# A change to a kernel

A Trainium2 kernel in raw Bass. Each change is traced through the code before it is run; then its result is given, and at the end why.

## The inputs

From the reference program:

~~~python
kernel_name = 'mk_gnn_ffn_d4_gnn_r16_d9afd5'
~~~

The reference program's inputs, by name, type and shape:

~~~text
x: float32 [625, 512]
src: int32 [20000]
dst: int32 [20000]
edge_type_32: int32 [20000]
edge_weight: float32 [20000]
edge_weight1: float32 [20000, 1]
L0_gnn_weight: float32 [8, 512, 512]
L0_gnn_bias: float32 [512]
L0_ffn_Wg: float32 [512, 16]
L0_ffn_bg: float32 [16]
L0_ffn_We: float32 [16, 512, 512]
L0_ffn_be: float32 [16, 512]
L1_gnn_W_conv: float32 [512, 128]
L1_gnn_b_conv: float32 [128]
L1_gnn_W_lin: float32 [128, 512]
L1_gnn_b_lin: float32 [512]
L1_ffn_gate_weight: float32 [1, 512, 8]
L1_ffn_experts: float32 [8, 512, 512]
L2_gnn_bases: float32 [8, 512, 512]
L2_gnn_w_comp: float32 [32, 8]
L2_gnn_h_bias: float32 [512]
L2_ffn_W_ih: float32 [4, 2048, 512]
L2_ffn_W_hh: float32 [4, 2048, 512]
L2_ffn_b_ih: float32 [4, 2048]
L2_ffn_b_hh: float32 [4, 2048]
L2_ffn_W_sel: float32 [4, 1536]
L2_ffn_b_sel: float32 [4]
L3_gnn_W1: float32 [512, 1024]
L3_gnn_att_src1: float32 [4, 256]
L3_gnn_att_dst1: float32 [4, 256]
L3_gnn_b1: float32 [1024]
L3_gnn_W2: float32 [1024, 1024]
L3_gnn_att_src2: float32 [4, 256]
L3_gnn_att_dst2: float32 [4, 256]
L3_gnn_b2: float32 [1024]
L3_gnn_fcW: float32 [1024, 512]
L3_gnn_fcb: float32 [512]
L3_ffn_r_w1: float32 [512, 128]
L3_ffn_r_b1: float32 [128]
L3_ffn_r_w2: float32 [128, 3]
L3_ffn_r_b2: float32 [3]
L3_ffn_wq0: float32 [512, 512]
L3_ffn_wk0: float32 [512, 512]
L3_ffn_wv0: float32 [512, 512]
L3_ffn_wo0: float32 [512, 512]
L3_ffn_wq1: float32 [512, 512]
L3_ffn_wk1: float32 [512, 256]
L3_ffn_wv1: float32 [512, 256]
L3_ffn_wo1: float32 [512, 512]
L3_ffn_wq2: float32 [512, 512]
L3_ffn_wk2: float32 [512, 64]
L3_ffn_wv2: float32 [512, 64]
L3_ffn_wo2: float32 [512, 512]
~~~

## The kernel

This version passes the check below. Parts that the changes do not touch are left out, as marked.

~~~python
from contextlib import ExitStack
import concourse.bass as bass
from concourse import mybir
from concourse.alu_op_type import AluOpType as ALU
F32 = mybir.dt.float32
F16 = mybir.dt.float16
BF16 = mybir.dt.bfloat16
U32 = mybir.dt.uint32
I32 = mybir.dt.int32
ACT = mybir.ActivationFunctionType
X_AXIS = mybir.AxisListType.X
RMAX = bass.bass_isa.ReduceOp.absmax
N = 625
D = 512
R = 125
NT = N // R
KC = D // 128
E = 20000
# ... lines 19 to 25 stand in the diff
def allocate(nc, ctx, I):
    B = Buffers()
    B.I = I
    def sb(name, shape, dt):
        return ctx.enter_context(nc.sbuf_tensor(name, shape, dt))
    def sem(name):
        return ctx.enter_context(nc.semaphore(name))
    B.x = sb("x", [R, NT, D], F32)
    B.xn_full = sb("xn", [128, NT * D], F32)
    B.xn = B.xn_full[0:R, :].rearrange("p (j d) -> p j d", j=NT)
    B.xnT = sb("xnT", [128, KC * N], F32)
    B.ident = sb("ident", [128, 128], F32)
    B.iota_h = sb("iota_h", [R, N], F16)
    B.iota_f = sb("iota_f", [R, N], F32)
    B.ones = sb("ones", [128, 128], F32)
    B.zero = sb("zero", [128, 512], BF16)
    B.srci = sb("srci", [R, ET], I32)
    B.w = sb("w", [R, ET], F32)
    B.srcf = sb("srcf", [R, ET], F32)
    B.dstf = sb("dstf", [R, ET], F32)
    B.cnt = sb("cnt", [R, NT, N], F32)
    B.wdeg = sb("wdeg", [R, NT], F32)
    B.stats = sb("ln_stats_sb", [R, NT, 6], F32)
    B.mv = sb("ln_mv", [R, NT, 2], F32)
    B.var = sb("ln_var_sb", [R, NT], F32)
    B.root = sb("ln_root", [R, NT], F32)
    B.rstd = sb("ln_rstd_sb", [R, NT], F32)
    B.bank = [ctx.enter_context(nc.psum_tensor(f"bank{i}", [128, 512], F32)) for i in range(8)]
    B.ln_stats, B.ln_aggr, B.ln_rstd, B.ln_norm, B.ln_turn, B.ln_xnT, B.ln_var, B.ln_sqrt = [
        sem(n) for n in ("ln_stats", "ln_aggr", "ln_rstd", "ln_norm", "ln_turn", "ln_xnT", "ln_var", "ln_sqrt")]
    B.ln_calls = 0
    return B
def load_constants(nc, B):
    I = B.I
    with ExitStack() as ctx:
        loaded = ctx.enter_context(nc.semaphore("const_loaded"))
# ... lines 62 to 123 left out
def count_edges(nc, ctx, B):
    I = B.I
    def sb(name, shape, dt):
        return here.enter_context(nc.sbuf_tensor(name, shape, dt))
    def sem(name):
        return nc.alloc_semaphore(name)
    (loaded, cast, wsplit, hot_ready, hot_used, wcols, done) = [
        sem("cnt_" + n) for n in "loaded cast wsplit hot_ready hot_used wcols done".split()]
    evac = sem("cnt_evac")
    S = N + 3
    TAIL = S - 512
    with ExitStack() as here:
# ... lines 136 to 180 left out
        def _(pe):
            for i in range(7):
                nc.tensor.matmul(B.bank[i][0:R, :], B.zero[0:R, 0:R], B.zero[0:R, :], start=True, stop=False)
            def add(k, b):
# ... lines 185 to 196 left out
def chebyshev(nc, ctx, B):
    I = B.I
    K = I["L0_gnn_weight"].shape[0]
    def sb(name, shape, dt):
        return here.enter_context(nc.sbuf_tensor(name, shape, dt))
    def sem(name):
        return nc.alloc_semaphore(name)
# ... lines 204 to 207 left out
    w_loaded = (w_loaded0, w_loaded1)
    xnT = B.xnT[:].rearrange("p (c n) -> p c n", c=KC)
    with ExitStack() as here:
        wk = sb("cheb_w", [128, 2, KC, D], F32)
        bias = sb("cheb_bias", [1, D], F32)
# ... lines 213 to 323 left out
def route_expert(nc, ctx, B):
    I = B.I
    EX = I["L0_ffn_Wg"].shape[1]
    def sb(name, shape, dt):
        return here.enter_context(nc.sbuf_tensor(name, shape, dt))
    def sem(name):
        return nc.alloc_semaphore(name)
# ... lines 331 to 334 left out
    xnT = B.xnT[:].rearrange("p (c n) -> p c n", c=KC)
    with ExitStack() as here:
# ... lines 337 to 345 left out
        score = sb("route_score", [1, EX], F32)
        total_e = sb("route_total_e", [1, 1], F32)
        inv = sb("route_inv", [1, 1], F32)
        best = sb("route_best", [1, 8], F32)
        pick = sb("route_pick", [1, 8], U32)
        gate = sb("route_gate", [1, 1], F32)
        gates = sb("route_gates", [R, 1], F32)
# ... lines 353 to 411 left out
SLOTS = 16
LOT = 4
AHEAD = 2
def gcn(nc, ctx, B):
    I = B.I
    H = I["L1_gnn_W_conv"].shape[1]
    def sb(name, shape, dt):
        return here.enter_context(nc.sbuf_tensor(name, shape, dt))
    def sem(name):
        return nc.alloc_semaphore(name)
    (loaded, deg_step, root_done, rsqrt_step, h_done, h_scaled, h_stored, idx_kept, hot_ready,
     hot_used, agg_done, agg_kept, bias_ready, bias_done, out_done) = [sem("gcn_" + n) for n in (
         "loaded deg_step root_done rsqrt_step h_done h_scaled h_stored idx_kept hot_ready "
         "hot_used agg_done agg_kept bias_ready bias_done out_done").split()]
# ... lines 426 to 428 left out
    xnT = B.xnT[:].rearrange("p (c n) -> p c n", c=KC)
    with ExitStack() as here:
# ... lines 431 to 442 left out
        rows = sb("gcn_rows", [R, SLOTS, H], F32)
# ... lines 444 to 467 left out
        def _(dve):
# ... lines 469 to 489 left out
            with dve.Fori(0, ET // SLOTS) as g:
                for i in range(SLOTS):
                    k = g * SLOTS + i
                    dve.wait_ge(hot_used, k + 1)
                    if i % LOT == 0:
                        at = (i + AHEAD * LOT) % SLOTS
# ... lines 496 to 550 left out
def choose_experts(nc, ctx, B):
    I = B.I
    EX = I["L1_ffn_experts"].shape[0]
    ROUNDS = -(-(N // EX) // 8)
    SPARE = 8 * ROUNDS - N // EX
    def sb(name, shape, dt):
        return here.enter_context(nc.sbuf_tensor(name, shape, dt))
    def sem(name):
        return nc.alloc_semaphore(name)
# ... lines 560 to 563 left out
    w_loaded = (w_loaded0, w_loaded1)
    xnT = B.xnT[:].rearrange("p (c n) -> p c n", c=KC)
    with ExitStack() as here:
        wg = sb("choose_wg", [128, KC, EX], F32)
        we = sb("choose_we", [128, 2, KC, D], F32)
        gates = sb("choose_gates", [R, NT, EX], F32)
# ... lines 570 to 577 left out
        order = sb("choose_order", [R, NT, EX], F32)
# ... lines 579 to 687 left out
def relational(nc, ctx, B):
    with nc.sbuf_tensor("rel_largest", [128, L2_BASES + 2], F32) as largest:
        B.largest = largest
        relational_rows(nc, ctx, B)
        relational_sum(nc, ctx, B)
def relational_rows(nc, ctx, B):
    I = B.I
# ... lines 695 to 699 left out
    def sb(name, shape, dt):
        return here.enter_context(nc.sbuf_tensor(name, shape, dt))
    def sem(name):
        return nc.alloc_semaphore(name)
# ... lines 704 to 707 left out
    w_loaded = (w_loaded0, w_loaded1)
# ... lines 709 to 711 left out
    B.rel_h = nc.dram_tensor("rel_h", (N * NR, D), F32, kind="Internal").ap()
    xnT = B.xnT[:].rearrange("p (c n) -> p c n", c=KC)
# ... lines 714 to 834 left out
BUFS = 4
def relational_sum(nc, ctx, B):
    I = B.I
    NR = I["c_w_compT"].shape[1]
    NB = L2_BASES
    def sb(name, shape, dt):
        return here.enter_context(nc.sbuf_tensor(name, shape, dt))
    def sem(name):
        return nc.alloc_semaphore(name)
    (loaded, idx_step, max_step, max_all, scale_step, norm_ready, hi_ready, lo_ready, hot_ready, used, bias_done,
     done) = [sem("sum_" + n) for n in (
         "loaded idx_step max_step max_all scale_step norm_ready hi_ready lo_ready hot_ready used bias_done "
         "done").split()]
    gathered = [sem(f"sum_gathered{i}") for i in range(SLOTS)]
    idx_ready = [sem(f"sum_idx_ready{i}") for i in range(SLOTS // LOT)]
    with ExitStack() as here:
        et = sb("sum_et", [R, ET], I32)
        norm = sb("sum_norm", [R, ET], F32)
        bias = sb("sum_bias", [1, D], F32)
# ... lines 854 to 856 left out
        rows = sb("sum_rows", [R, SLOTS, D], F32)
        parts = sb("sum_parts", [R, BUFS, 2, D], F16)
# ... lines 859 to 865 left out
        scale, inv = bits[0:R, 0:1].bitcast(F32), bits[0:R, 1:2].bitcast(F32)
# ... lines 867 to 886 left out
        def _(dve):
# ... lines 888 to 923 left out
            with dve.Fori(0, ET // SLOTS) as g:
                for i in range(SLOTS):
                    k = dve.snap(g * SLOTS + i)
                    dve.wait_ge(used, k + 1)
                    if i % LOT == 0:
                        at = (i + AHEAD * LOT) % SLOTS
                        nc.vector.tensor_copy(idx[:, at:at + LOT], idx_all[:, bass.ds(k + AHEAD * LOT, LOT)]
                                              ).then_inc(idx_ready[at // LOT], 1)
                    nc.vector.tensor_scalar(hot[:, i % BUFS, :], B.iota_h[:], B.dstf[:, bass.ds(k, 1)], None,
                                            ALU.is_equal).then_inc(hot_ready, 1)
                    dve.wait_ge(hi_ready, k + 1)
                    nc.vector.scalar_tensor_tensor(out=parts[:, i % BUFS, 1, :], in0=rows[:, i, :],
                                                   scalar=norm[:, bass.ds(k, 1)], in1=parts[:, i % BUFS, 0, :],
                                                   op0=ALU.mult, op1=ALU.subtract).then_inc(lo_ready, 1)
            dve.wait_ge(bias_done, 1)
            for m in range(NT):
                nc.vector.tensor_tensor(B.x[:, m, :], B.x[:, m, :], B.bank[NT][0:R, :], ALU.add
                                        ).then_inc(scale_step, 1)
            for m in range(NT):
                dve.wait_ge(scale_step, 8 + m)
                dve.wait_ge(done, m + 1)
                nc.vector.scalar_tensor_tensor(out=B.x[:, m, :], in0=B.bank[m][0:R, :], scalar=inv, in1=B.x[:, m, :],
                                               op0=ALU.mult, op1=ALU.add)
        @block.scalar
        def _(act):
            act.wait_ge(norm_ready, 1)
            with act.Fori(0, ET // SLOTS) as g:
                for i in range(SLOTS):
# ... lines 952 to 957 left out
                    nc.scalar.activation(parts[:, i % BUFS, 0, :], rows[:, i, :], ACT.Copy,
                                         scale=norm[:, bass.ds(k, 1)]).then_inc(hi_ready, 1)
        @block.tensor
        def _(pe):
            pe.wait_ge(loaded, 48)
            nc.tensor.matmul(B.bank[NT][0:R, :], B.ones[0:1, 0:R], bias[:], start=True, stop=True
# ... lines 964 to 967 left out
            with pe.Fori(0, ET // SLOTS) as g:
                for i in range(SLOTS):
                    pe.wait_ge(lo_ready, g * SLOTS + i + 1)
                    pe.wait_ge(hot_ready, g * SLOTS + i + 1)
                    for m in range(NT):
                        for a in range(2):
                            last = nc.tensor.matmul(B.bank[m][0:R, :], hot[:, i % BUFS, m * R:(m + 1) * R],
                                                    parts[:, i % BUFS, a, :], start=False, stop=False)
                    last.then_inc(used, 1)
            for m in range(NT):
                nc.tensor.matmul(B.bank[m][0:R, :], B.zero[0:R, 0:R], B.zero[0:R, :], start=False, stop=True
                                 ).then_inc(done, 1)
# ... lines 980 to 1080 stand in the diff
                                            stop=(c == KC - 1))
            last.then_inc(lx_done, 1)
BLOCKS = CELLS * KC * 4
SHIFT = 2
def lstm(nc, ctx, B):
    lstm_inputs(nc, ctx, B)
    with ExitStack() as here:
        def sb(name, shape, dt):
            return here.enter_context(nc.sbuf_tensor("lstm_" + name, shape, dt))
# ... lines 1090 to 1095 stand in the diff
        split_weights(nc, ctx, B, L)
        lstm_steps(nc, ctx, B, L)
        add_hidden(nc, ctx, B, L)
def split_weights(nc, ctx, B, L):
    I = B.I
    def sb(name, shape, dt):
        return here.enter_context(nc.sbuf_tensor("split_" + name, shape, dt))
    def sem(name):
        return nc.alloc_semaphore("split_" + name)
    (s_loaded, max_step, max_all, scale_step, scale_ready, hi_ready, lo_ready) = [sem(n) for n in (
        "s_loaded max_step max_all scale_step scale_ready hi_ready lo_ready").split()]
    w_loaded = [sem(f"w_loaded{s}") for s in range(CELLS)]
    PER = BLOCKS // CELLS
    parts = L.raw[:].bitcast(F16).rearrange("p n (a k) -> p n a k", a=2)
    with ExitStack() as here:
        mx = sb("mx", [128, CELLS], F32)
# ... lines 1112 to 1117 left out
        scale = bits[:, 0:1].bitcast(F32)
        @block.sync
        def _(sp):
            for s in range(CELLS):
                sp.dma_start(L.raw[:, SHIFT + s * PER:SHIFT + (s + 1) * PER, :], I["c_w_hh"][s]
                             ).then_inc(w_loaded[s], 16)
            sp.dma_start(L.lx, B.lx.rearrange("(a t) s -> a (t s)", a=1)).then_inc(s_loaded, 16)
            sp.dma_start(L.wsel[:], I["c_w_sel_state"]).then_inc(s_loaded, 16)
            sp.wait_ge(s_loaded, 32)
        @block.vector
        def _(dve):
            for s in range(CELLS):
                dve.wait_ge(w_loaded[s], 16)
                nc.vector.tensor_reduce(mx[:, s:s + 1], L.raw[:, SHIFT + s * PER:SHIFT + (s + 1) * PER, :].rearrange(
                    "p n k -> p (n k)"), X_AXIS, ALU.max, apply_absolute_value=True).then_inc(max_step, 1)
            dve.wait_ge(max_step, CELLS)
            nc.vector.tensor_reduce(mx1[:], mx[:], X_AXIS, ALU.max).then_inc(max_step, 1)
            dve.wait_ge(max_all, 1)
            nc.vector.tensor_scalar(expo[:], mxa[:].bitcast(I32), 23, None, ALU.logical_shift_right
                                    ).then_inc(scale_step, 1)
            dve.wait_ge(scale_step, 1)
            nc.vector.tensor_scalar(expo[:], expo[:], 32, None, ALU.max).then_inc(scale_step, 1)
            dve.wait_ge(scale_step, 2)
            nc.vector.tensor_scalar(code[:, 0:1], expo[:], -1.0, 268.0, ALU.mult, ALU.add).then_inc(scale_step, 1)
            nc.vector.tensor_scalar(code[:, 1:2], expo[:], -24.0, None, ALU.add).then_inc(scale_step, 1)
            dve.wait_ge(scale_step, 4)
# ... lines 1144 to 1149 stand in the diff
                                               in1=parts[:, n, 0, :], op0=ALU.mult, op1=ALU.subtract
                                               ).then_inc(lo_ready, 1)
        @block.gpsimd
        def _(pool):
            pool.wait_ge(max_step, CELLS + 1)
            nc.gpsimd.partition_all_reduce(mxa[:], mx1[:], 128, RMAX).then_inc(max_all, 1)
        @block.scalar
        def _(act):
            act.wait_ge(scale_ready, 1)
            for n in range(BLOCKS):
                if n >= SHIFT:
                    act.wait_ge(lo_ready, n - SHIFT + 1)
# ... lines 1162 to 1215 stand in the diff
                pool.wait_ge(h_ready, n)
                nc.gpsimd.tensor_copy(L.h[:, bass.ds(t * 4, 4)], state[:, 4:8]).then_inc(h_kept, 1)
            keep(0, 1)
            with pool.Fori(1, STEPS) as t:
                keep(t, t + 1)
# ... lines 1221 to 1235 stand in the diff
            with act.Fori(1, STEPS - 1) as t:
                activate(act.snap(t + 1))
# ... lines 1238 to 1278 stand in the diff
                    with pe.Else():
                        cell(1)
                with pe.Else():
                    with pe.If(s < 3):
# ... lines 1283 to 1308 stand in the diff
                dve.wait_ge(ig_ready, n)
                nc.vector.tensor_tensor(state[:, 0:4], fc[:], ig[:], ALU.add).then_inc(c_ready, 1)
            def weigh_h(n):
                dve.wait_ge(sig_o, n)
                nc.vector.tensor_tensor(h_weight[:], L.wsel[:, :, 4:8], act_out[:, 12:16].rearrange(
                    "p (a k) -> p a k", a=1).to_broadcast((128, CELLS, KC)), ALU.mult).then_inc(h_weight_ready, 1)
            def new_h(n):
                dve.wait_ge(tc_ready, n)
                nc.vector.scalar_tensor_tensor(out=state[:, 4:8], in0=act_out[:, 12:16], scalar=H_SCALE, in1=tc[:],
                                               op0=ALU.mult, op1=ALU.mult).then_inc(h_ready, 1)
                dve.wait_ge(h_ready, n)
                nc.vector.tensor_copy(h_parts[:, :, 0], state[:, 4:8]).then_inc(h_hi_ready, 1)
                dve.wait_ge(h_hi_ready, n)
                nc.vector.tensor_tensor(h_parts[:, :, 1], state[:, 4:8], h_parts[:, :, 0], ALU.subtract
                                        ).then_inc(h_lo_ready, 1)
            def choose(t):
                dve.wait_ge(init, 1)
                dve.wait_ge(score_done, t)
                nc.vector.max(top[:], score).then_inc(top_ready, 1)
                dve.wait_ge(init, 1)
                dve.wait_ge(top_ready, t)
# ... lines 1330 to 1370 stand in the diff
    with nc.Block() as block:
        @block.tensor
        def _(pe):
            for m in range(NT):
                for c in range(KC):
                    last = nc.tensor.transpose(B.bank[m][0:R, c * 128:(c + 1) * 128], h[:, m * R:(m + 1) * R, c],
                                               B.ident[:])
                last.then_inc(turned, 1)
        @block.vector
        def _(dve):
            for m in range(NT):
                dve.wait_ge(turned, m + 1)
                for c in range(KC):
                    x = B.x[:, m, :].rearrange("p (q c r) -> p q c r", q=4, c=KC)[:, :, c, :]
                    nc.vector.scalar_tensor_tensor(
                        out=x, in0=B.bank[m][0:R, c * 128:(c + 1) * 128].rearrange("p (q r) -> p q r", q=4),
                        scalar=1.0 / H_SCALE, in1=x, op0=ALU.mult, op1=ALU.add)
HEADS = 4
HID = 256
HH = HEADS * HID
def graph_attention(nc, ctx, B):
    I = B.I
    with ExitStack() as here:
        def sb(name, shape, dt):
            return here.enter_context(nc.sbuf_tensor(name, shape, dt))
# ... lines 1396 to 1402 left out
        xnT = B.xnT[:].rearrange("p (c n) -> p c n", c=KC)
        gat_layer(nc, ctx, B, G, 1, xnT, KC)
# ... lines 1405 to 1408 left out
def add_self_loops(nc, ctx, B, G):
    loaded, looped = [nc.alloc_semaphore("loops_" + n) for n in ("loaded", "looped")]
# ... lines 1411 to 1423 left out
def gat_layer(nc, ctx, B, G, layer, inT, kc):
    I = B.I
    def sb(name, shape, dt):
        return here.enter_context(nc.sbuf_tensor(f"gat{layer}_" + name, shape, dt))
    def sem(name):
        return nc.alloc_semaphore(f"gat{layer}_" + name)
# ... lines 1430 to 1433 left out
    with ExitStack() as here:
        w = sb("w", [128, kc, HH], F32)
        att = sb("att", [R, 2, HH], F32)
        bias = sb("bias", [R, HH], F32)
# ... lines 1438 to 1448 left out
        inv = sb("inv", [R, 4], F32)
        res = sb("res", [R, 2, HID], F32)
        block = here.enter_context(nc.Block())
        TILES = [(hd, m) for hd in range(HEADS) for m in range(NT)]
# ... lines 1453 to 1562 left out
        def _(dve):
# ... lines 1564 to 1600 left out
            def finish(i):
                hd, m = TILES[i]
                s = slice(i % 4, i % 4 + 1)
                dve.wait_ge(p_ready, i + 1)
                nc.vector.tensor_scalar(total[:, s], total[:, s], 1e-16, None, ALU.add).then_inc(step, 1)
                dve.wait_ge(step, 2 * NT + 2 * i + 1)
                nc.vector.reciprocal(inv[:, s], total[:, s]).then_inc(step, 1)
                dve.wait_ge(step, 2 * NT + 2 * i + 2)
                dve.wait_ge(out_done, i + 1)
                if i >= 2:
                    dve.wait_ge(kept, i - 1)
                nc.vector.scalar_tensor_tensor(out=res[:, i % 2, :], in0=B.bank[6 + i % 2][0:R, 0:HID],
                                               scalar=inv[:, s], in1=bias[:, hd * HID:(hd + 1) * HID],
                                               op0=ALU.mult, op1=ALU.add).then_inc(scaled, 1)
# ... lines 1615 to 1634 left out
def gat_turn(nc, ctx, B, G, layer):
    turned, kept_a, kept_v = [nc.alloc_semaphore(f"gat_turn{layer}_{n}")
# ... lines 1637 to 1660 left out
def gat_head(nc, ctx, B, G):
    I = B.I
    loaded, done = [nc.alloc_semaphore("fc_" + n) for n in ("loaded", "done")]
    C = HH // 128
    with ExitStack() as here:
        w = here.enter_context(nc.sbuf_tensor("fc_w", [128, C, D], F32))
        bias = here.enter_context(nc.sbuf_tensor("fc_bias", [1, D], F32))
# ... lines 1668 to 1686 left out
AH = 8
DK = D // AH
KV = (8, 4, 1)
def routed_attention(nc, ctx, B):
    I = B.I
    NK = len(KV)
    def sb(name, shape, dt):
        return here.enter_context(nc.sbuf_tensor("att_" + name, shape, dt))
    def sem(name):
        return nc.alloc_semaphore("att_" + name)
# ... lines 1697 to 1702 left out
    STAGES = 3
    w_loaded = [sem(f"w_loaded{i}") for i in range(STAGES)]
    xnT = B.xnT[:].rearrange("p (c n) -> p c n", c=KC)
    PAIRS = [(w, i) for w in "qkvo" for i in range(NK)]
    TILES = [(hd, m) for hd in range(AH) for m in range(NT)]
    M = len(TILES)
    with ExitStack() as here:
# ... lines 1710 to 1719 left out
        score = sb("score", [1, 8], F32)
        best = sb("best", [1, 8], F32)
        pick = sb("pick", [1, 8], U32)
# ... lines 1723 to 1735 left out
        inv = sb("inv", [R, 2], F32)
# ... lines 1737 to 1842 left out
        def _(act):
# ... lines 1844 to 1851 left out
            def expo(i):
# ... lines 1853 to 1857 left out
                nc.scalar.activation(p[:, i % 2, 0:500], B.bank[b][0:R, 0:500], ACT.Exp, bias=nmx[:, i % 2:i % 2 + 1],
                                     scale=DK ** -0.5, accum_out=s2[:, i % 2, 0:1])
                nc.scalar.activation(p[:, i % 2, 500:N], B.bank[b + 1][0:R, 0:R], ACT.Exp,
                                     bias=nmx[:, i % 2:i % 2 + 1], scale=DK ** -0.5, accum_out=s2[:, i % 2, 1:2]
# ... lines 1862 to 1882 left out
        def _(pe):
# ... lines 1884 to 1895 left out
            for n in range(2 * KC):
# ... lines 1897 to 1902 left out
                for c in range(KC):
                    wt = wmix[:, which, c, c2 * 128:(c2 + 1) * 128]
# ... lines 1905 to 1967 left out
def store(nc, ctx, B, out):
    stored = nc.alloc_semaphore("out_stored")
    with nc.Block() as block:
        @block.sync
        def _(sp):
            sp.dma_start(out.rearrange("(j p) d -> p j d", p=R), B.x[:]).then_inc(stored, 16)
            sp.wait_ge(stored, 16)
def program(nc, I, out):
    with ExitStack() as ctx:
        B = allocate(nc, ctx, I)
        load_constants(nc, B)
        for stage in (count_edges, chebyshev, route_expert, gcn, choose_experts, relational, lstm, graph_attention,
                      routed_attention):
            if stage is not count_edges:
                layernorm(nc, B)
            with nc.cleanup_on_exit():
                stage(nc, ctx, B)
        store(nc, ctx, B, out)
def lay_out(inputs):
    import numpy as np
    out = {k: np.ascontiguousarray(v) for k, v in inputs.items()}
    out["c_ident"] = np.eye(128, dtype=np.float32)
# ... lines 1990 to 2004 stand in the diff
    out["c_w_sel_state"] = np.ascontiguousarray(np.concatenate([c, h], 2))
    out["c_w_sel_x"] = np.ascontiguousarray(w[:, 1024:].reshape(4, 4, 128).transpose(2, 1, 0))
    return out
def kernel(**inputs):
    import numpy as _np
    import concourse.bacc as _bacc
    from concourse import mybir as _mybir
    from concourse.bass_utils import run_bass_kernel_spmd as _run
    nc = _bacc.Bacc("TRN2", target_bir_lowering=False, num_devices=1)
    arrays, aps = {}, {}
    for name, a in lay_out(inputs).items():
        arrays[f"in_{name}"] = a
        aps[name] = nc.dram_tensor(f"in_{name}", a.shape, _mybir.dt.from_np(a.dtype), kind="ExternalInput").ap()
    out = nc.dram_tensor("out_0", (625, 512), _mybir.dt.from_np(_np.dtype("float32")), kind="ExternalOutput").ap()
# ... lines 2019 to 2021 left out
~~~

## The check

Each version is built for the chip and then run in the instruction-level simulator with its race detector on. The run must end, and the outputs must be finite and agree with the reference within bounds. A version can fail by a data race, a semaphore race, a deadlock, NaN or inf, wrong values, a read of memory that it has not written, or a refusal by the build. The simulator fills memory that was never written with NaN and refuses most reads of bytes that still belong to an earlier tile.

## Change 1, to the kernel above

~~~diff
--- before.py
+++ after.py
@@ -19,7 +19,7 @@
 ET = E // R
 EPS = 1e-5
 BIG = 1e30
-WARM_PICK, WARM_GATES = 4, 4
+HALVES_AHEAD = 1
 H_SCALE = 1024.0
 class Buffers:
     pass
@@ -980,101 +980,118 @@
 STEPS = N
 CELLS = 4
 GC = D // 128 * 4
-CHUNK = 25
-RING = 3 * CHUNK
+GATES = 4
+XG_CHUNK = 5
+XG_SLOTS = 3
+XG_RING = XG_SLOTS * XG_CHUNK
+XG_ROWS = GATES * 4 * 3
 def lstm_inputs(nc, ctx, B):
     I = B.I
     def sb(name, shape, dt):
         return here.enter_context(nc.sbuf_tensor("xg_" + name, shape, dt))
     def sem(name):
         return nc.alloc_semaphore("xg_" + name)
-    (b_loaded, bias_ready, done, kept_a, kept_v, lx_done, lx_kept, lx_stored) = [sem(n) for n in (
-        "b_loaded bias_ready done kept_a kept_v lx_done lx_kept lx_stored").split()]
+    (b_loaded, bias_ready, done, value_ready, hi_ready, rest_ready, mid_ready, lo_ready, lx_done, lx_kept,
+     lx_stored) = [sem(n) for n in (
+         "b_loaded bias_ready done value_ready hi_ready rest_ready mid_ready lo_ready lx_done lx_kept "
+         "lx_stored").split()]
     w_loaded = [sem(f"w_loaded{i}") for i in range(2)]
-    stored = [sem(f"stored{i}") for i in range(2)]
-    B.xg = nc.dram_tensor("lstm_xg", (CELLS, 128, STEPS * GC), F32, kind="Internal").ap()
+    stored = [sem(f"stored{i}") for i in range(4)]
+    GROUPS = GATES * 4
+    TILES = GROUPS * NT
+    B.xg = nc.dram_tensor("lstm_xg", (GROUPS, 3, STEPS, 512), BF16, kind="Internal").ap()
     B.lx = nc.dram_tensor("lstm_lx", (STEPS, CELLS), F32, kind="Internal").ap()
     xnT = B.xnT[:].rearrange("p (c n) -> p c n", c=KC)
-    CUT = 313
-    LOADS = 2 * CELLS
     with ExitStack() as here:
-        w = sb("w", [128, 2, KC, GC // 2, 128], F32)
-        b_ih = sb("b_ih", [128, CELLS * GC], F32)
-        b_hh = sb("b_hh", [128, CELLS * GC], F32)
+        w = sb("w", [128, 2, KC, 512], F32)
+        b_ih = sb("b_ih", [R, GROUPS, 512], F32)
+        b_hh = sb("b_hh", [R, GROUPS, 512], F32)
         ws = sb("ws", [128, KC, CELLS], F32)
         bs = sb("bs", [1, CELLS], F32)
-        g = sb("g", [128, 2, STEPS, GC], F32)
+        value = sb("value", [R, 4, 512], F32)
+        parts = sb("parts", [R, 4, 3, 512], BF16)
         lx = sb("lx_sb", [R, NT, CELLS], F32)
         block = here.enter_context(nc.Block())
         @block.sync
         def _(sp):
-            sp.dma_start(b_ih[:], I["c_b_ih"]).then_inc(b_loaded, 16)
-            sp.dma_start(b_hh[:], I["c_b_hh"]).then_inc(b_loaded, 16)
+            sp.dma_start(w[:, 0], I["c_w_ih"][0]).then_inc(w_loaded[0], 16)
+            sp.dma_start(b_ih[:].rearrange("p g d -> p (g d)"), I["c_b_ih"].rearrange("(a d) -> a d", a=1).to_broadcast((R, 8192))).then_inc(b_loaded, 16)
+            sp.dma_start(b_hh[:].rearrange("p g d -> p (g d)"), I["c_b_hh"].rearrange("(a d) -> a d", a=1).to_broadcast((R, 8192))).then_inc(b_loaded, 16)
             sp.dma_start(ws[:], I["c_w_sel_x"]).then_inc(b_loaded, 16)
             sp.dma_start(bs[:], I["L2_ffn_b_sel"].rearrange("(a s) -> a s", a=1)).then_inc(b_loaded, 16)
-            for n in range(LOADS):
+            for n in range(1, GROUPS):
                 if n >= 2:
-                    sp.wait_ge(done, GC // 2 * (n - 1))
-                sp.dma_start(w[:, n % 2], I["c_w_ih"][n // 2, :, :, n % 2]).then_inc(w_loaded[n % 2], 16)
+                    sp.wait_ge(done, NT * (n - 1))
+                sp.dma_start(w[:, n % 2], I["c_w_ih"][n]).then_inc(w_loaded[n % 2], 16)
             sp.wait_ge(lx_kept, 1)
             sp.dma_start(B.lx.rearrange("(j p) s -> p j s", p=R), lx[:]).then_inc(lx_stored, 16)
             sp.wait_ge(lx_stored, 16)
         @block.gpsimd
         def _(pool):
-            for s in range(CELLS):
-                pool.wait_ge(kept_a, GC * (s + 1))
-                pool.wait_ge(kept_v, GC * (s + 1))
-                pool.dma_start(B.xg[s], g[:, s % 2].rearrange("p t g -> p (t g)")).then_inc(stored[s % 2], 16)
-            for i in range(2):
-                pool.wait_ge(stored[i], 16 * (CELLS // 2))
+            for i in range(TILES):
+                n, m = i // NT, i % NT
+                pool.wait_ge(lo_ready, i + 1)
+                pool.dma_start(B.xg[n, :, m * R:(m + 1) * R, :].rearrange("a t g -> t a g"), parts[:, i % 4]
+                               ).then_inc(stored[i % 4], 16)
+            for k in range(4):
+                pool.wait_ge(stored[k], 16 * (TILES // 4))
         @block.vector
         def _(dve):
+            def take(i):
+                dve.wait_ge(done, i + 1)
+                nc.vector.tensor_tensor(value[:, i % 4], B.bank[i % 6][0:R, :], b_ih[:, i // NT], ALU.add
+                                        ).then_inc(value_ready, 1)
+            def take_rest(i):
+                dve.wait_ge(hi_ready, i + 1)
+                nc.vector.tensor_tensor(value[:, i % 4], value[:, i % 4], parts[:, i % 4, 0], ALU.subtract
+                                        ).then_inc(rest_ready, 1)
+            def take_lo(i):
+                dve.wait_ge(mid_ready, i + 1)
+                nc.vector.tensor_tensor(parts[:, i % 4, 2], value[:, i % 4], parts[:, i % 4, 1], ALU.subtract
+                                        ).then_inc(lo_ready, 1)
             dve.wait_ge(b_loaded, 64)
             nc.vector.tensor_tensor(b_ih[:], b_ih[:], b_hh[:], ALU.add).then_inc(bias_ready, 1)
             dve.wait_ge(bias_ready, 1)
-            for s in range(CELLS):
-                if s >= 2:
-                    dve.wait_ge(stored[s % 2], 16 * (s // 2))
-                for c in range(GC):
-                    i = s * GC + c
-                    dve.wait_ge(done, i + 1)
-                    nc.vector.tensor_scalar(g[:, s % 2, CUT:STEPS, c], B.bank[2 * (i % 4) + 1][:, 0:STEPS - CUT],
-                                            b_ih[:, i:i + 1], None, ALU.add).then_inc(kept_v, 1)
+            for i in range(TILES + 2):
+                if i < TILES:
+                    take(i)
+                if 1 <= i <= TILES:
+                    take_rest(i - 1)
+                if i >= 2:
+                    take_lo(i - 2)
             dve.wait_ge(lx_done, 1)
-            nc.vector.tensor_copy(lx[:], B.bank[0][0:R, 0:NT * CELLS].rearrange("p (j s) -> p j s", j=NT)
+            nc.vector.tensor_copy(lx[:], B.bank[7][0:R, 0:NT * CELLS].rearrange("p (j s) -> p j s", j=NT)
                                   ).then_inc(lx_kept, 1)
         @block.scalar
         def _(act):
-            act.wait_ge(bias_ready, 1)
-            for s in range(CELLS):
-                if s >= 2:
-                    act.wait_ge(stored[s % 2], 16 * (s // 2))
-                for c in range(GC):
-                    i = s * GC + c
-                    act.wait_ge(done, i + 1)
-                    nc.scalar.activation(g[:, s % 2, 0:CUT, c], B.bank[2 * (i % 4)][:, 0:CUT], ACT.Identity,
-                                         bias=b_ih[:, i:i + 1]).then_inc(kept_a, 1)
+            def keep_hi(i):
+                if i >= 4:
+                    act.wait_ge(stored[i % 4], 16 * (i // 4))
+                act.wait_ge(value_ready, i + 1)
+                nc.scalar.copy(parts[:, i % 4, 0], value[:, i % 4]).then_inc(hi_ready, 1)
+            def keep_mid(i):
+                act.wait_ge(rest_ready, i + 1)
+                nc.scalar.copy(parts[:, i % 4, 1], value[:, i % 4]).then_inc(mid_ready, 1)
+            for i in range(TILES + 1):
+                if i < TILES:
+                    keep_hi(i)
+                if i >= 1:
+                    keep_mid(i - 1)
         @block.tensor
         def _(pe):
-            for i in range(CELLS * GC):
-                n = i // (GC // 2)
-                if i % (GC // 2) == 0:
+            for i in range(TILES):
+                n, m = i // NT, i % NT
+                if m == 0:
                     pe.wait_ge(w_loaded[n % 2], 16 * (n // 2 + 1))
-                if i >= 4:
-                    pe.wait_ge(kept_a, i - 3)
-                    pe.wait_ge(kept_v, i - 3)
+                if i >= 6:
+                    pe.wait_ge(value_ready, i - 5)
                 for c in range(KC):
-                    wt = w[:, n % 2, c, i % (GC // 2), :]
-                    nc.tensor.matmul(B.bank[2 * (i % 4)][:, 0:CUT], wt, xnT[:, c, 0:CUT], start=(c == 0),
-                                     stop=(c == KC - 1))
-                    last = nc.tensor.matmul(B.bank[2 * (i % 4) + 1][:, 0:N - CUT], wt, xnT[:, c, CUT:N],
+                    last = nc.tensor.matmul(B.bank[i % 6][0:R, :], xnT[:, c, m * R:(m + 1) * R], w[:, n % 2, c, :],
                                             start=(c == 0), stop=(c == KC - 1))
                 last.then_inc(done, 1)
             pe.wait_ge(b_loaded, 64)
-            pe.wait_ge(kept_a, CELLS * GC)
-            pe.wait_ge(kept_v, CELLS * GC)
-            for m in range(NT):
-                o = B.bank[0][0:R, m * CELLS:(m + 1) * CELLS]
+            for m in range(NT):
+                o = B.bank[7][0:R, m * CELLS:(m + 1) * CELLS]
                 nc.tensor.matmul(o, B.ones[0:1, 0:R], bs[:], start=True, stop=False)
                 for c in range(KC):
                     last = nc.tensor.matmul(o, xnT[:, c, m * R:(m + 1) * R], ws[:, c, :], start=False,
@@ -1090,6 +1107,7 @@
         L = Buffers()
         L.raw = sb("w", [128, BLOCKS + SHIFT, 512], F32)
         L.inv = sb("inv_scale", [128, 1], F32)
+        L.up = sb("up_scale", [128, 1], F32)
         L.wsel = sb("wsel", [128, CELLS, 8], F32)
         L.lx = B.xn_full[0:1, 0:STEPS * CELLS]
         L.h = B.xnT
@@ -1144,6 +1162,7 @@
             nc.vector.tensor_scalar(bits[:], code[:], 23, None, ALU.logical_shift_left).then_inc(scale_ready, 1)
             dve.wait_ge(scale_ready, 1)
             nc.vector.tensor_copy(L.inv[:], bits[:, 1:2].bitcast(F32)).then_inc(scale_step, 1)
+            nc.vector.tensor_scalar(L.up[:], scale, H_SCALE, None, ALU.mult).then_inc(scale_step, 1)
             for n in range(BLOCKS):
                 dve.wait_ge(hi_ready, n + 1)
                 nc.vector.scalar_tensor_tensor(out=parts[:, n, 1, :], in0=L.raw[:, n + SHIFT, :], scalar=scale,
@@ -1162,54 +1181,58 @@
                 nc.scalar.activation(parts[:, n, 0, :], L.raw[:, n + SHIFT, :], ACT.Copy, scale=scale
                                      ).then_inc(hi_ready, 1)
 def lstm_steps(nc, ctx, B, L):
+    I = B.I
     def sb(name, shape, dt):
         return here.enter_context(nc.sbuf_tensor("step_" + name, shape, dt))
     def sem(name):
         return nc.alloc_semaphore("step_" + name)
-    (init, xg_loaded, input_score_ready, score_done, top_ready, picked, xgs_ready, done_f, done_ig, done_o, summed_f,
-     summed_ig, summed_o, gates_f, gates_ig, gates_o, sig_f, sig_i, tanh_g, sig_o, fc_ready, ig_ready, c_ready,
-     tc_ready, h_weight_ready, h_ready, h_hi_ready, h_lo_ready, h_kept) = [sem(n) for n in (
-         "init xg_loaded input_score_ready score_done top_ready picked xgs_ready done_f done_ig done_o summed_f "
-         "summed_ig summed_o gates_f gates_ig gates_o sig_f sig_i tanh_g sig_o fc_ready ig_ready c_ready "
-         "tc_ready h_weight_ready h_ready h_hi_ready h_lo_ready h_kept").split()]
+    (init, cleared, rows_loaded, rows_ready, xg_loaded, injected, input_score_ready, score_done, top_ready, picked,
+     done_f, done_g, done_i, done_o, summed_f, summed_g, summed_i, summed_o, sig_f, sig_i, tanh_g, sig_o, fc_ready,
+     ig_ready, c_ready, tc_ready, h_weight_ready, h_ready, h_hi_ready, h_lo_ready, h_kept) = [sem(n) for n in (
+         "init cleared rows_loaded rows_ready xg_loaded injected input_score_ready score_done top_ready picked "
+         "done_f done_g done_i done_o summed_f summed_g summed_i summed_o sig_f sig_i tanh_g sig_o fc_ready "
+         "ig_ready c_ready tc_ready h_weight_ready h_ready h_hi_ready h_lo_ready h_kept").split()]
     w = L.raw[:, 0:BLOCKS, :].bitcast(F16).rearrange("p (s c q) (a k) -> p s c q a k", s=CELLS, c=KC, a=2)
-    part_f = (0, 4, B.bank[0], done_f, summed_f, gates_f)
-    part_ig = (4, 12, B.bank[1], done_ig, summed_ig, gates_ig)
-    part_o = (12, 16, B.bank[2], done_o, summed_o, gates_o)
-    parts = (part_f, part_ig, part_o)
-    score = B.bank[3][0:1, 0:8]
-    idle = B.bank[4]
+    part_f = (0, B.bank[0], done_f, summed_f)
+    part_g = (1, B.bank[1], done_g, summed_g)
+    part_i = (2, B.bank[2], done_i, summed_i)
+    part_o = (3, B.bank[3], done_o, summed_o)
+    parts = (part_f, part_g, part_i, part_o)
+    score = B.bank[4][0:1, 0:8]
+    halves = [(c, a) for c in range(KC) for a in range(2)]
     with ExitStack() as here:
-        xg = sb("xg", [128, CELLS, RING * GC], F32)
-        xgs = sb("xgs", [128, GC], F32)
+        xg = sb("xg", [128, XG_RING * 512], BF16)
+        rows_f = sb("rows_f", [128, GATES, 128], F32)
+        rows = sb("rows", [128, GATES, 128], BF16)
         state = sb("state", [128, 8], F32)
         h_parts = sb("h_parts", [128, KC, 32], F16)
         input_score = sb("input_score", [1, CELLS], F32)
         top = sb("top", [1, 8], F32)
         pick = sb("pick", [1, 8], U32)
         summed = sb("summed", [128, GC], F32)
-        gates = sb("gates", [128, GC], F32)
         act_out = sb("act_out", [128, GC], F32)
         tc = sb("tc", [128, 4], F32)
         h_weight = sb("h_weight", [128, CELLS, KC], F32)
         fc = sb("fc", [128, 4], F32)
         ig = sb("ig", [128, 4], F32)
         block = here.enter_context(nc.Block())
+        xg_rows = B.xg.rearrange("n a t g -> (n a) (t g)")
+        BLOCK = XG_CHUNK * 512
         @block.sync
         def _(sp):
-            for k in range(3):
-                sp.dma_start(xg[:, :, k * CHUNK * GC:(k + 1) * CHUNK * GC],
-                             B.xg[:, :, k * CHUNK * GC:(k + 1) * CHUNK * GC].rearrange("s p g -> p s g")
+            sp.dma_start(rows_f[:], I["c_xg_rows"]).then_inc(rows_loaded, 16)
+            sp.wait_ge(cleared, 1)
+            for k in range(XG_SLOTS):
+                sp.dma_start(xg[0:XG_ROWS, k * BLOCK:(k + 1) * BLOCK], xg_rows[:, k * BLOCK:(k + 1) * BLOCK]
                              ).then_inc(xg_loaded, 16)
                 sp.wait_ge(xg_loaded, 16 * (k + 1))
-            with sp.Fori(3, STEPS // CHUNK) as k:
+            with sp.Fori(XG_SLOTS, STEPS // XG_CHUNK) as k:
                 sp.wait_ge(init, 1)
                 sp.wait_ge(xg_loaded, k * 16)
-                sp.wait_ge(xgs_ready, (k - 2) * CHUNK)
-                sp.dma_start(xg[:, :, bass.ds((k % 3) * (CHUNK * GC), CHUNK * GC)],
-                             B.xg[:, :, bass.ds(k * (CHUNK * GC), CHUNK * GC)].rearrange("s p g -> p s g")
+                sp.wait_ge(injected, (k - (XG_SLOTS - 1)) * XG_CHUNK - 1)
+                sp.dma_start(xg[0:XG_ROWS, bass.ds((k % XG_SLOTS) * BLOCK, BLOCK)], xg_rows[:, bass.ds(k * BLOCK, BLOCK)]
                              ).then_inc(xg_loaded, 16)
-            sp.wait_ge(xg_loaded, STEPS // CHUNK * 16)
+            sp.wait_ge(xg_loaded, STEPS // XG_CHUNK * 16)
         @block.gpsimd
         def _(pool):
             def keep(t, n):
@@ -1221,15 +1244,20 @@
         @block.scalar
         def _(act):
             def activate(n, ahead=True):
-                act.wait_ge(gates_f, n)
-                nc.scalar.activation(act_out[:, 0:4], gates[:, 0:4], ACT.Sigmoid).then_inc(sig_f, 1)
-                act.wait_ge(gates_ig, n)
-                nc.scalar.activation(act_out[:, 4:8], gates[:, 4:8], ACT.Sigmoid).then_inc(sig_i, 1)
-                nc.scalar.activation(act_out[:, 8:12], gates[:, 8:12], ACT.Tanh).then_inc(tanh_g, 1)
+                act.wait_ge(summed_f, n)
+                nc.scalar.activation(act_out[:, 0:4], summed[:, 0:4], ACT.Sigmoid, scale=L.inv[:, 0:1]
+                                     ).then_inc(sig_f, 1)
+                act.wait_ge(summed_g, n)
+                nc.scalar.activation(act_out[:, 4:8], summed[:, 4:8], ACT.Tanh, scale=L.inv[:, 0:1]
+                                     ).then_inc(tanh_g, 1)
+                act.wait_ge(summed_i, n)
+                nc.scalar.activation(act_out[:, 8:12], summed[:, 8:12], ACT.Sigmoid, scale=L.inv[:, 0:1]
+                                     ).then_inc(sig_i, 1)
                 if ahead:
                     nc.scalar.copy(input_score[:], L.lx[:, bass.ds(n * CELLS, CELLS)]).then_inc(input_score_ready, 1)
-                act.wait_ge(gates_o, n)
-                nc.scalar.activation(act_out[:, 12:16], gates[:, 12:16], ACT.Sigmoid).then_inc(sig_o, 1)
+                act.wait_ge(summed_o, n)
+                nc.scalar.activation(act_out[:, 12:16], summed[:, 12:16], ACT.Sigmoid, scale=L.inv[:, 0:1]
+                                     ).then_inc(sig_o, 1)
                 act.wait_ge(c_ready, n)
                 nc.scalar.activation(tc[:], state[:, 0:4], ACT.Tanh).then_inc(tc_ready, 1)
             activate(1)
@@ -1238,41 +1266,54 @@
             activate(STEPS, ahead=False)
         @block.tensor
         def _(pe):
-            def keep_clock_up(products):
-                for _ in range(products):
-                    nc.tensor.matmul(idle[:], w[:, 0, 0, 0, 0, 0:128], w[:, 0, 0, 0, 0, :], start=True, stop=True)
+            def inject(part, at):
+                p, bank, _, _ = part
+                return nc.tensor.matmul(bank[:], rows[:, p, :], xg[:, at], start=True, stop=False)
+            def add_half(part, s, c, a, stop):
+                p, bank, _, _ = part
+                for q in range(4):
+                    last = nc.tensor.matmul(bank[32 * q:32 * q + 32, 128 * s:128 * s + 128], h_parts[:, c, :],
+                                            w[:, s, c, q, a, 128 * p:128 * p + 128], start=False, stop=stop,
+                                            tile_position=(0, 32 * q))
+                return last
             pe.wait_ge(init, 1)
+            pe.wait_ge(rows_ready, 1)
+            pe.wait_ge(xg_loaded, 16)
+            for part in parts:
+                inject(part, slice(0, 512)).then_inc(part[2], 1)
             with pe.Fori(1, STEPS) as t:
+                pe.wait_ge(xg_loaded, (t // XG_CHUNK + 1) * 16)
+                at = bass.ds((t % XG_RING) * 512, 512)
+                for part in parts:
+                    pe.wait_ge(part[3], t)
+                    last = inject(part, at)
+                last.then_inc(injected, 1)
                 pe.wait_ge(init, 1)
                 pe.wait_ge(input_score_ready, t)
                 nc.tensor.matmul(score[:, 0:CELLS], B.ones[0:1, 0:1], input_score[:], start=True, stop=False)
                 pe.wait_ge(c_ready, t)
                 for k in range(KC):
                     nc.tensor.matmul(score[:, 0:CELLS], state[:, k:k + 1], L.wsel[:, :, k], start=False, stop=False)
+                pe.wait_ge(tc_ready, t)
                 pe.wait_ge(h_weight_ready, t)
-                pe.wait_ge(tc_ready, t)
                 for k in range(KC):
                     last = nc.tensor.matmul(score[:, 0:CELLS], tc[:, k:k + 1], h_weight[:, :, k], start=False,
                                             stop=(k == KC - 1))
                 last.then_inc(score_done, 1)
-                keep_clock_up(WARM_PICK - 1)
                 pe.wait_ge(init, 1)
                 pe.wait_ge(h_lo_ready, t)
-                keep_clock_up(1)
+                for s in range(CELLS):
+                    for part in parts:
+                        for c, a in halves[:HALVES_AHEAD]:
+                            add_half(part, s, c, a, stop=False)
                 pe.wait_ge(init, 1)
                 pe.wait_ge(picked, t)
                 s = pe.value_load(pick[0:1, 0:1])
                 def cell(s):
-                    for first, end, bank, done, _, _ in parts:
-                        for c in range(KC):
-                            for a in range(2):
-                                for q in range(4):
-                                    last = nc.tensor.matmul(
-                                        bank[32 * q:32 * q + 32, 0:32 * (end - first)], h_parts[:, c, :],
-                                        w[:, s, c, q, a, 32 * first:32 * end],
-                                        start=(c == 0 and a == 0), stop=(c == KC - 1 and a == 1),
-                                        tile_position=(0, 32 * q))
-                        last.then_inc(done, 1)
+                    for part in parts:
+                        for c, a in halves[HALVES_AHEAD:]:
+                            last = add_half(part, s, c, a, stop=(c == KC - 1 and a == 1))
+                        last.then_inc(part[2], 1)
                 with pe.If(s < 2):
                     with pe.If(s < 1):
                         cell(0)
@@ -1283,26 +1324,19 @@
                         cell(2)
                     with pe.Else():
                         cell(3)
-                keep_clock_up(WARM_GATES)
         @block.vector
         def _(dve):
-            def add_rows(part, t):
-                first, end, bank, done, summed_part, _ = part
-                dve.wait_ge(done, t)
-                nc.vector.tensor_reduce(summed[:, first:end], bank[:, 0:32 * (end - first)].rearrange(
+            def add_rows(part, s, n):
+                p, bank, done, summed_part = part
+                dve.wait_ge(done, n)
+                nc.vector.tensor_reduce(summed[:, 4 * p:4 * p + 4], bank[:, bass.ds(s * 128, 128)].rearrange(
                     "p (b r) -> p b r", r=32), X_AXIS, ALU.add, apply_transpose=True).then_inc(summed_part, 1)
-            def add_input(part, t):
-                first, end, _, _, summed_part, gates_part = part
-                dve.wait_ge(summed_part, t)
-                nc.vector.scalar_tensor_tensor(out=gates[:, first:end], in0=summed[:, first:end],
-                                               scalar=L.inv[:, 0:1], in1=xgs[:, first:end], op0=ALU.mult,
-                                               op1=ALU.add).then_inc(gates_part, 1)
             def forget(n):
                 dve.wait_ge(sig_f, n)
                 nc.vector.tensor_tensor(fc[:], act_out[:, 0:4], state[:, 0:4], ALU.mult).then_inc(fc_ready, 1)
             def new_i(n):
+                dve.wait_ge(tanh_g, n)
                 dve.wait_ge(sig_i, n)
-                dve.wait_ge(tanh_g, n)
                 nc.vector.tensor_tensor(ig[:], act_out[:, 4:8], act_out[:, 8:12], ALU.mult).then_inc(ig_ready, 1)
             def new_c(n):
                 dve.wait_ge(fc_ready, n)
@@ -1330,41 +1364,30 @@
                 nc.vector.max_index(pick[:], top[:], score).then_inc(picked, 1)
                 dve.wait_ge(init, 1)
                 dve.wait_ge(picked, t)
-                s = dve.value_load(pick[0:1, 0:1], min_val=0, max_val=CELLS - 1)
-                dve.wait_ge(xg_loaded, (t // CHUNK + 1) * 16)
-                nc.vector.tensor_copy(xgs[:], xg[:, bass.ds(s, 1), bass.ds((t % RING) * GC, GC)]
-                                      ).then_inc(xgs_ready, 1)
-            def finish(t, n):
-                add_rows(part_f, t)
-                dve.wait_ge(xgs_ready, t)
-                add_input(part_f, t)
-                add_rows(part_ig, t)
+                return dve.value_load(pick[0:1, 0:1], min_val=0, max_val=CELLS - 1)
+            def finish(s, t, n):
+                add_rows(part_f, s, n)
+                add_rows(part_g, s, n)
                 forget(n)
-                add_input(part_ig, t)
-                add_rows(part_o, t)
+                add_rows(part_i, s, n)
+                add_rows(part_o, s, n)
                 new_i(n)
-                add_input(part_o, t)
-                dve.wait_ge(h_kept, t)
+                if t is not None:
+                    dve.wait_ge(h_kept, t)
                 new_c(n)
                 weigh_h(n)
                 new_h(n)
+            nc.vector.memset(xg[:], 0.0).then_inc(cleared, 1)
             nc.vector.memset(score, -3e38)
             nc.vector.memset(state[:], 0.0)
             nc.vector.memset(h_parts[:], 0.0).then_inc(init, 1)
             dve.wait_ge(init, 1)
-            dve.wait_ge(xg_loaded, 16)
-            for first, end, _, _, _, gates_part in parts:
-                nc.vector.tensor_copy(gates[:, first:end], xg[:, 0, first:end]).then_inc(gates_part, 1)
-            forget(1)
-            new_i(1)
-            new_c(1)
-            weigh_h(1)
-            new_h(1)
-            choose(1)
-            with dve.Fori(1, STEPS - 1) as t:
-                finish(t, t + 1)
-                choose(t + 1)
-            finish(STEPS - 1, STEPS)
+            dve.wait_ge(rows_loaded, 16)
+            nc.vector.tensor_scalar(rows[:], rows_f[:], L.up[:, 0:1], None, ALU.mult).then_inc(rows_ready, 1)
+            finish(0, None, 1)
+            with dve.Fori(1, STEPS) as t:
+                s = choose(t)
+                finish(s, t, t + 1)
 def add_hidden(nc, ctx, B, L):
     turned = nc.alloc_semaphore("hidden_turned")
     h = L.h[:].rearrange("p (t c) -> p t c", c=KC)
@@ -1990,15 +2013,18 @@
     out["c_w_compT"] = np.ascontiguousarray(out.pop("L2_gnn_w_comp").T)
     out["c_same16"] = np.tile(np.eye(16, dtype=np.float32), (8, 1))
     out["c_sel4"] = np.kron(np.eye(4, dtype=np.float32), np.ones((1, 125), np.float32))
-    order = [1, 0, 2, 3]
+    order = [1, 2, 0, 3]
     w = out.pop("L2_ffn_W_ih").reshape(4, 4, 4, 4, 32, 4, 128)[:, order]
-    w = w.transpose(0, 6, 5, 1, 3, 2, 4).reshape(4, 128, 4, 2, 8, 128)
-    out["c_w_ih"] = np.ascontiguousarray(w)
+    out["c_w_ih"] = np.ascontiguousarray(w.transpose(1, 2, 6, 5, 0, 3, 4).reshape(16, 128, 4, 512))
     w = out.pop("L2_ffn_W_hh").reshape(4, 4, 4, 4, 32, 4, 4, 32)[:, order]
     out["c_w_hh"] = np.ascontiguousarray(w.transpose(0, 5, 7, 6, 2, 1, 3, 4).reshape(4, 128, 16, 512))
     for name in ("b_ih", "b_hh"):
         b = out.pop("L2_ffn_" + name).reshape(4, 4, 4, 4, 32)[:, order]
-        out["c_" + name] = np.ascontiguousarray(b.transpose(2, 4, 0, 1, 3).reshape(128, 64))
+        out["c_" + name] = np.ascontiguousarray(b.transpose(1, 2, 0, 3, 4).reshape(8192))
+    rows = np.zeros((128, 4, 128), np.float32)
+    for n in range(16):
+        rows[3 * n:3 * n + 3, n // 4, 32 * (n % 4)] = 1.0
+    out["c_xg_rows"] = rows
     w = out.pop("L2_ffn_W_sel")
     h, c = (w[:, i * 512:(i + 1) * 512].reshape(4, 4, 4, 32).transpose(1, 3, 0, 2).reshape(128, 4, 4)
             for i in range(2))
~~~

### Trace

1. Hunks in order.
 - Constants: `WARM_*` go, `HALVES_AHEAD = 1` comes.
 - `lstm_inputs`: `CHUNK`/`RING` become `XG_CHUNK=5`, `XG_RING=15`, `XG_ROWS=48`. `B.xg` becomes DRAM bf16 (16, 3, 625, 512). New `value` and `parts` have 4 slots. Banks 0-5 rotate and `lx` moves to bank 7.
 - `lstm`/`split_weights`: adds `L.up`.
 - `lstm_steps`: four parts on banks 0-3, score on bank 4, `xg`, `rows_f`, `rows`. Adds `cleared`, `rows_loaded`, `rows_ready`, `injected`. Removes `xgs`, `gates` and the idle products.
 - `lay_out`: gate order f, g, i, o; new `c_w_ih`, biases and `c_xg_rows`.

2. Weight loads. Group 0 goes out first, group 1 needs no wait, and n>=2 waits `done >= 5*(n-1)`. For n=2 that is 5, which means group 0's five tiles are done, so slot 0 is free. PE waits `w_loaded[n % 2] >= 16*(n//2+1)`; n=15 gives 128 after eight loads. Only one load per slot is in flight, so no partial count passes. `b_loaded` at 64 is exactly four full DMAs.

3. Can PE overwrite an unread bank? Tile i uses bank i%6 and waits `value_ready >= i-5`. Tile 6 waits 1, which is `take(0)`. Tile 79 waits 74, which is `take(73)`, bank 1, and 79%6 = 1. The output is [125, 512] fp32, one bank. `take` has one PSUM and one SBUF input, which VectorE allows.

4. Three-way split, slot i%4. `take` -> `value_ready` -> `keep_hi` -> `hi_ready` -> `take_rest` (in place) -> `rest_ready` -> `keep_mid` -> `mid_ready` -> `take_lo` -> `lo_ready`. Each read of a just-written value passes through a semaphore, so the warning about DVE's DRAIN not covering a read-after-write is respected.
 Reuse: `take(4)` is preceded on DVE by `take_lo(0)` at trip 2, which waited for `mid_ready >= 1`, so both ScalarE reads of slot 0 are over. Could `take_lo(4)` overwrite `parts` while it is being stored? It has no `stored` wait, but `mid_ready >= 5` follows `keep_hi(4)`, whose line is `act.wait_ge(stored[i % 4], 16 * (i // 4))`, here 16. One store per slot is in flight.

5. Cycle check there: DVE trip i runs take(i), rest(i-1), lo(i-2); ACT trip i runs hi(i), mid(i-1). `keep_hi(4)` needs store 0, which needs `take_lo(0)` at DVE trip 2, which needs `mid(0)` at ACT trip 1. ACT reaches it earlier. At the end, DVE trips 80 and 81 give rest(79), lo(78), lo(79), and ACT trip 80 gives mid(79). The stores total 20 per slot, 320, matching the final wait.

6. Dropping the `kept_*` waits before `lx` is harmless: bank 7 has no tile in this block. The bias and four sums run one after another per column group, and DVE reads after `lx_done`.

7. Space. `lstm_inputs`: w 16384, biases 65536, value 8192, parts 12288, about 102 KB, against about 113 KB before (g alone was 80000). In the steps `xg` 15360 + rows 3072 = 18432 against 19200. Both shrink, and `L.up` adds a few bytes.

8. Layout. `c_w_ih` transposes to gate, q, k, c, s, b, j: group n = 4*gate + q, column 128s+32b+j. The bias uses the same order. `c_w_hh` keeps gate-major columns, so `128*p` selects the gate. `c_xg_rows` puts rows 3n..3n+2 into gate n//4, column 32*(n%4), matching `"n a t g -> (n a) (t g)"`. The injected sum lands on row 32q; the transposing reduction sums the 32 rows of each block, giving partition 32q+j, column b. Order [1,2,0,3] is f, g, i, o, and Tanh sits on columns 4:8. Consistent.

9. Scale. `scale` has exponent code 268-e and `L.inv` e-24, so scale*inv = 2^-10. `L.up` = scale*1024, so up*inv = 1. Being a power of two, it is exact in bf16. Three bf16 parts carry about 24 bits of the input. `L.up` is written after the `scale_ready` wait and read in a later block, as `L.inv` is.

10. Unwritten bytes in `xg`? Only 48 partitions are loaded but PE reads 128. DVE clears all first; `sp.wait_ge(cleared, 1)` precedes the loads, and PE waits `xg_loaded`. `rows` is written after `rows_loaded >= 16`, and PE waits `rows_ready`.

11. Ring reuse. Chunk k replaces chunk k-3, whose last step is 5(k-3)+4 = 5k-11. The wait is `(k-2)*5-1` = 5k-11, and `injected` equals t after step t. For k=3: 4, step 4 read. For k=124: 609, step 609, the last of chunk 121. The -1 is right because step 0 increments `done` only. PE at t=15 needs 64, chunk 3, available after step 4; at t=624 it needs 2000, chunk 124. One load is in flight at a time.

12. PSUM bits. `inject` with start=True covers all 128 partitions and 512 columns of its bank, clearing then setting every bit, so each later `add_half` (start=False) accumulates. The four q matmuls are column tiles in different quadrants with the same row group, which the Trainium skill's PSUM page permits in one bank. Unselected cells get one stray half, but the next `inject` overwrites them, and DVE reads only `s*128..`. Selected cells get half 0 plus seven more: all eight.
 Step 0 is read, and unselected columns are left, without stop=True. Is that illegal? The same page says `last_mm` has no observable effect and a synchronised read mid-group is allowed. Whether the builder or simulator is stricter is not stated.

13. Bank hazards. `inject` at t waits `part[3] >= t`, the reduction of that bank at n=t. DVE's read n=t+1 waits for done t+1, which is incremented on the part's last matmul. MATMULs complete in program order, so the earlier ones are finished. Bank 4 is rewritten at t+1 only after `input_score_ready`, whose chain passes `summed_i` t+1, after DVE's `choose(t)`.

14. Recurrence. finish(0, None, 1), then t=1..624 with choose(t), finish(s, t, t+1). `done` reaches 625, matching n=625. `h_kept >= t` before `new_c` covers keep(t-1, t), so `state` is free; n=1 needs none. `summed` slices are rewritten at n+1 only after DVE waited on sig_f, tanh_g, sig_i and sig_o of n. `h_parts` is rewritten only after done n+1, when PE has finished with it. `add_half` ahead waits `h_lo_ready >= t`. `act_out` and `tc` follow the same chains.

15. Deadlock over one trip: PE waits summed t, then input score, `c_ready`, `tc_ready`, `h_weight_ready`, then signals score. DVE supplies summed, `c_ready` and `h_weight_ready` in finish(n=t) before choose(t); ACT supplies the input score and `tc_ready` and needs only summed and `c_ready`. PE then needs `h_lo_ready` and `picked`, both issued by DVE without any done t+1. The chain moves.

16. Weighing. Addresses, counts, layout and scale agree at the first, middle and last trips. The riskiest new access is the accumulation and read in banks 0-3, closed by `pe.wait_ge(part[3], t)` and by `inject`'s full-bank start. What remains is tool strictness over unclosed groups. A pass is expected.

Verdict before the run: it passes the check (chance of passing: 80 in 100).

### Result

The version failed with a data race.

~~~text
RaceCondition: Single-core race (core 0)
WRITE(xg_value) without proper synchronization with prior op READ(xg_value) which is DVE instruction #1574, but this WRITE is only synchronized with DVE instructions through #1573.
Prior Instruction I-4729 : DVE TensorTensor wait:S[xg_mid_ready]>=1 out=[dt.bfloat16@xg_parts_set+1024:[[6144, 125], [1, 512]]] in=[dt.float32@xg_value_set:[[2048, 125], [1, 512]], dt.bfloat16@xg_parts_set+512:[[6144, 125], [1, 512]]] op=AluOpType.subtract  update:S[xg_lo_ready]++1
Current Instruction I-4737 : DVE TensorTensor wait:S[xg_done]>=5 out=[dt.float32@xg_value_set:[[2048, 125], [1, 512]]] in=[dt.float32@bank4_set:[[512, 125], [1, 512]], dt.float32@xg_b_ih_set:[[8192, 125], [1, 512]]] op=AluOpType.add  update:S[xg_value_ready]++1
~~~

## Why change 1 failed

Another version passed the same check. Against the failing version:

~~~diff
--- before.py
+++ after.py
@@ -1038,6 +1038,8 @@
         @block.vector
         def _(dve):
             def take(i):
+                if i >= 4:
+                    dve.wait_ge(lo_ready, i - 3)
                 dve.wait_ge(done, i + 1)
                 nc.vector.tensor_tensor(value[:, i % 4], B.bank[i % 6][0:R, :], b_ih[:, i // NT], ALU.add
                                         ).then_inc(value_ready, 1)
@@ -1266,9 +1268,9 @@
             activate(STEPS, ahead=False)
         @block.tensor
         def _(pe):
-            def inject(part, at):
+            def inject(part, at, stop):
                 p, bank, _, _ = part
-                return nc.tensor.matmul(bank[:], rows[:, p, :], xg[:, at], start=True, stop=False)
+                return nc.tensor.matmul(bank[:], rows[:, p, :], xg[:, at], start=True, stop=stop)
             def add_half(part, s, c, a, stop):
                 p, bank, _, _ = part
                 for q in range(4):
@@ -1280,13 +1282,13 @@
             pe.wait_ge(rows_ready, 1)
             pe.wait_ge(xg_loaded, 16)
             for part in parts:
-                inject(part, slice(0, 512)).then_inc(part[2], 1)
+                inject(part, slice(0, 512), stop=True).then_inc(part[2], 1)
             with pe.Fori(1, STEPS) as t:
                 pe.wait_ge(xg_loaded, (t // XG_CHUNK + 1) * 16)
                 at = bass.ds((t % XG_RING) * 512, 512)
                 for part in parts:
                     pe.wait_ge(part[3], t)
-                    last = inject(part, at)
+                    last = inject(part, at, stop=False)
                 last.then_inc(injected, 1)
                 pe.wait_ge(init, 1)
                 pe.wait_ge(input_score_ready, t)
~~~

`take_lo(i)` reads `value[:, i % 4]` on VectorE, and `take(i + 4)` overwrites that slot on the same engine. `take(i)` waits only with `dve.wait_ge(done, i + 1)`. In the message `take(4)` (`wait:S[xg_done]>=5`) writes slot 0, last read by `take_lo(0)` (`wait:S[xg_mid_ready]>=1`).

VectorE issues `take(2)`, `take_rest(1)`, `take_lo(0)`, then `take(3)`, `take_rest(2)`, `take_lo(1)`, `take(4)`. The latest proof of completion before `take(4)` is `mid_ready >= 2`: `keep_mid(1)` had waited `rest_ready >= 2`, so `take_rest(1)` was done. That fits "through #1573"; `take_lo(0)` is the next instruction, #1574. `done >= 5` adds nothing, since PE waits on `value_ready` only from tile 6. The gap recurs on every later tile.

The repair adds `dve.wait_ge(lo_ready, i - 3)` for `i >= 4`. `take(4)` then waits 1, which is `take_lo(0)` complete. It cures the missing order and cannot block, the awaited instruction being earlier on the queue. The other hunks give `inject` a `stop` argument, True at step 0 only; they do not touch `value` or the order that the message reports.

The checker's rule, from the message, is that program order on VectorE does not order one compute instruction's write after an earlier compute instruction's read. The chip is probably unharmed: the Trainium skill calls VectorE strict FIFO, and three VectorE instructions lie between; its measured hazard is a read after a write.

On a chip. Only the checker objects to this; by the code and the pages no harm to the result on a chip follows (not run).

The trace in hindsight. Step 4 went wrong. It wrote "`take(4)` is preceded on DVE by `take_lo(0)` at trip 2, which waited for `mid_ready >= 1`, so both ScalarE reads of slot 0 are over." That settles ScalarE's two reads but skips the slot's last reader, `take_lo(0)` itself, which takes `value[:, i % 4]` as input. Being earlier on the VectorE queue was accepted as being finished.

On VectorE itself the same step applied the semaphore requirement to reads after writes only; for the slot's reuse it looked at ScalarE's reads and the store, never at VectorE's own last read. Listing the waits on `lo_ready` would have shown it: in `lstm_inputs` only `pool.wait_ge(lo_ready, i + 1)` uses it, and VectorE never does. Tracing `mid_ready >= 2` back reaches `take_rest(1)` and stops one instruction short of `take_lo(0)`.

Step 16 therefore ranked the riskiest access in another block than the one the message names. Whether its doubt about the unclosed group at step 0 was justified is not shown, because the run stopped earlier and the passing version closes that group with `stop=True`. The buffer sizes in step 7 and the chunk arithmetic in step 11 recount correctly.

To carry over. When a change adds a rotating buffer whose last reader and next writer sit on the same VectorE queue, find a wait that proves that last read complete before the slot is rewritten, because this checker does not accept queue order.
